# A change to a kernel

A Trainium2 kernel in raw Bass. Each change is traced through the code before it is run; then its result is given, and at the end why.

## The inputs

From the reference program:

~~~python
kernel_name = 'mk_decoder_preln_d4_seqx_r8_38d19d'
~~~

The reference program's inputs, by name, type and shape:

~~~text
x: float32 [32, 64, 256]
ctx_2048: float32 [32, 64, 256]
mask_Bx1xSxS_fk0: float32 [32, 1, 64, 64]
L0_attn_Wq: float32 [256, 256]
L0_attn_bq: float32 [256]
L0_attn_Wk: float32 [256, 256]
L0_attn_bk: float32 [256]
L0_attn_Wv: float32 [256, 256]
L0_attn_bv: float32 [256]
L0_attn_Wo: float32 [256, 256]
L0_attn_bo: float32 [256]
L0_xattn_w: float32 [256]
L0_xattn_u: float32 [256]
L0_ffn_w_gate: float32 [1024, 256]
L0_ffn_w_up: float32 [1024, 256]
L0_ffn_w_down: float32 [256, 1024]
L1_attn_wq: float32 [256, 256]
L1_attn_wk: float32 [256, 64]
L1_attn_wv: float32 [256, 64]
L1_attn_wo: float32 [256, 256]
L1_xattn_Wq: float32 [256, 256]
L1_xattn_Wg: float32 [256, 256]
L1_xattn_bg: float32 [256]
L1_xattn_Wkv: float32 [512, 256]
L1_xattn_Wo: float32 [256, 256]
L1_ffn_w1: float32 [704, 256]
L1_ffn_w2: float32 [704, 256]
L1_ffn_w3: float32 [256, 704]
L2_attn_Win: float32 [1024, 256]
L2_attn_Wconv: float32 [512, 1, 4]
L2_attn_bconv: float32 [512]
L2_attn_Wx: float32 [160, 512]
L2_attn_Wdt: float32 [512, 128]
L2_attn_bdt: float32 [512]
L2_attn_Wout: float32 [256, 512]
L2_attn_A_log: float32 [512, 16]
L2_attn_D: float32 [512]
L2_xattn_Wq: float32 [256, 256]
L2_xattn_Wk: float32 [256, 256]
L2_xattn_Wv: float32 [256, 256]
L2_xattn_Wo: float32 [256, 256]
L2_xattn_gate: float32 [1, 32, 1, 1]
L2_ffn_gate_W_packed: int32 [2048, 128]
L2_ffn_gate_scales: float32 [2048, 8]
L2_ffn_up_W_packed: int32 [2048, 128]
L2_ffn_up_scales: float32 [2048, 8]
L2_ffn_down_W_packed: int32 [256, 1024]
L2_ffn_down_scales: float32 [256, 64]
L3_attn_Wqkv: float32 [8192, 256]
L3_attn_Wz: float32 [4096, 256]
L3_attn_Wb: float32 [32, 256]
L3_attn_Wa: float32 [32, 256]
L3_attn_conv_w: float32 [8192, 4]
L3_attn_dt_bias: float32 [32]
L3_attn_A_log: float32 [32]
L3_attn_norm_w: float32 [128]
L3_attn_Wout: float32 [256, 4096]
L3_xattn_decay: float32 []
L3_xattn_W_in: float32 [256, 256]
L3_xattn_b_in: float32 [256]
L3_xattn_W_out: float32 [256, 256]
L3_xattn_b_out: float32 [256]
L3_xattn_gamma: float32 [256]
L3_xattn_beta: float32 [256]
L3_ffn_gate_w: float32 [256, 32]
L3_ffn_wg: float32 [32, 256, 96]
L3_ffn_wu: float32 [32, 256, 96]
L3_ffn_wd: float32 [32, 96, 256]
L3_ffn_sg: float32 [256, 192]
L3_ffn_su: float32 [256, 192]
L3_ffn_sd: float32 [192, 256]
~~~

## The kernel

This version passes the check below. Parts that the changes do not touch are left out, as marked.

~~~python
from contextlib import ExitStack
import numpy as np
import concourse.bass as bass
from concourse import mybir
F32 = mybir.dt.float32
BF16 = mybir.dt.bfloat16
I32 = mybir.dt.int32
ALU = mybir.AluOpType
ACT = mybir.ActivationFunctionType
AX = mybir.AxisListType
P = 128
B, S, D = 32, 64, 256
TOK = B * S
NT = TOK // P
BPT = P // S
DC = D // P
CH = 512
NCH = TOK // CH
TPC = CH // P
# ... lines 20 to 28 left out
def bcm(ap, n):
    return ap.unsqueeze(1).broadcast_to([ap.shape[0], n, ap.shape[1]])
# ... lines 31 to 33 left out
    def sb(self, name, shape, dt=F32):
        return self.ctx.enter_context(self.nc.sbuf_tensor(f"{self.tag}_{name}", shape, dt))
# ... lines 36 to 46 left out
    xv = x.rearrange("(t b) s d -> (b s) t d", b=BPT)
# ... lines 48 to 57 left out
def row_stats(g, dve, tiles):
    dve.drain()
    for t in g.known[-1] if g.known else []:
        dve.bn_aggr(g.mv[:, t, :], g.st[:, t, :])
    for t in tiles:
        dve.bn_stats(g.st[:, t, :], g.X[:, t, :])
    g.known.append(list(tiles))
# ... lines 65 to 182 left out
def attention(nc, g, tag, norm, w, hd, scale, rope=False, bias=False, mask_dram=None, gate=None):
    H = D // hd
# ... lines 185 to 197 left out
        wo = s.sb("wo", [P, DC, D])
# ... lines 199 to 236 left out
        po = s.ps("po", [P, 2, D])
# ... lines 238 to 244 left out
        heads = lambda t: t.rearrange("p r (h k) -> p r h k", k=S)
        rows = lambda t: t.rearrange("p (c s) -> p c s", s=S)
        taken = {}
        def take(eng, sem, n=1):
            count = taken.setdefault(id(eng), {})
            count[sem] = count.get(sem, 0) + n
            eng.wait_ge(sem, count[sem])
# ... lines 252 to 273 left out
                def first():
                    inputs(0, 0)
                    keys(0, 0)
                    keys(1, 0) if NP == 1 else keys(0, 1)
                    keys(0, 0) if NP == 1 else keys(1, 0)
# ... lines 279 to 294 left out
                def project(i, wt, chunks, src, done, bank):
                    for n, c in enumerate(chunks):
                        for kc in range(DC):
                            mm = pe.matmul(bank[:, n * P:(n + 1) * P], wt[:, kc, c * P:(c + 1) * P],
                                           src[:, kc, i * P:(i + 1) * P], start=kc == 0, stop=kc == DC - 1)
                    mm.then_inc(done, 1)
# ... lines 301 to 793 left out
        py = s.ps("py", [P, D])
# ... lines 795 to 885 left out
                def silu(t):
                    act.wait_ge(gate_ready, t + 1)
                    if t >= 2:
                        act.wait_ge(h_ready, t - 1)
                    act.activation(e[t % 2][:, :].rearrange("p (a b) -> p a b", a=2), pg[:, :, 0:HW], ACT.Silu,
                                   scale=gs[:, 0, t:t + 1]).then_inc(e_ready, 1)
# ... lines 892 to 934 left out
                def gate(t):
                    pe.wait_ge(xqT_ready, t + 1)
                    if t == 0:
                        pe.wait_ge(wq_ready, 1)
                    else:
                        pe.wait_ge(e_ready, t)
                    wide(t, pg, wq[0], gate_ready)
# ... lines 942 to 990 left out
        wq, wg, wo = [s.sb(n, [P, DC, D]) for n in ("wq", "wg", "wo")]
# ... lines 992 to 1014 left out
        py = s.ps("py", [P, 2, D])
# ... lines 1016 to 1070 left out
                def project(n, h):
                    if h == 0:
                        pe.wait_ge(o_ready, 2 * n + 2)
                    if 2 * n + h:
                        pe.wait_ge(y_added, 2 * n + h)
                    for k in range(2):
                        t0 = (2 * h + k) * P
                        for c in range(DC):
                            mm = pe.matmul(py[:, k, :], oT[n % 2][:, c, t0:t0 + P], wo[:, c, :], start=c == 0, stop=c == DC - 1)
                    mm.then_inc(y_ready, 1)
# ... lines 1081 to 1215 left out
def l2_attn(nc, g, a):
    DI, N, K, R = 512, 16, 4, 128
    IC = DI // P
# ... lines 1219 to 1237 left out
        zs = [s.sb(f"zs{k}", [P, IC, CH]) for k in range(2)]
# ... lines 1239 to 1254 left out
        py = s.ps("py", [P, 2, CH])
# ... lines 1256 to 1266 left out
        tap = lambda k, c: vec[:, k, c:c + 1]
# ... lines 1268 to 1556 left out
def l2_ffn(nc, g, a):
    H, BW, NW, NIT = 2048, 256, 3, 3
    NBLK = H // BW
    W1 = 2 * NW * BW
    with ExitStack() as ctx:
# ... lines 1562 to 1585 left out
        py = s.ps("py", [P, 2, DC, CH])
# ... lines 1587 to 1595 left out
        before = [sum(u < k for u in units) for k in range(len(items) + 1)]
        turns = [k - before[k] for k in range(len(items) + 1)]
        flat3 = lambda t: t.rearrange("p a b c -> p (a b c)")
        with nc.Block() as block:
# ... lines 1600 to 1605 left out
            def _(pe):
# ... lines 1607 to 1620 left out
                def turn(k):
                    _, h, i = items[k]
                    pe.wait_ge(yt_ready, 2 * h + i + 1)
                    for half, bank in ((0, pg), (1, pu)):
                        for j in range(2):
                            for oc in range(DC):
                                t0 = (2 * half + j) * P
# ... lines 1628 to 1642 left out
            def _(act):
# ... lines 1644 to 1653 left out
                for k, x in enumerate(items):
# ... lines 1655 to 1663 left out
                    else:
                        _, h, i = x
                        act.wait_ge(sum_done, before[k] - 2 * (1 - i))
                        act.activation(yT[i][:, :, :], py[:, i, :, :], ACT.Copy).then_inc(yt_ready, 1)
                act.preload_act_table_set("natural_log_exp_and_others")
            @block.vector
            def _(dve):
# ... lines 1671 to 1687 left out
                def scales(b):
                    dve.wait_ge(sign_ready, b + 1)
                    both = sgn[:, :, :, :].rearrange("p a b c -> p a (b c)")
                    dve.tensor_tensor(both, both, bcm(scl[b % 2][:, :, :].rearrange("p b c -> p (b c)"), 2), ALU.mult).then_inc(scaled, 1)
# ... lines 1692 to 1694 left out
                def inner(k):
                    q = k % 2
                    dve.wait_ge(sq_ready, before[k] + 1)
                    dve.tensor_scalar(sq[q][:, :], sq[q][:, :], 0.044715, 1.0, ALU.mult, ALU.add)
                    dve.drain()
                    dve.tensor_tensor(sq[q][:, :], sq[q][:, :], pg[:, q, :], ALU.mult).then_inc(z_ready, 1)
# ... lines 1701 to 1713 left out
                for k, x in enumerate(items):
# ... lines 1715 to 1727 left out
                    else:
                        _, h, i = x
                        dve.wait_ge(tt_ready, turns[k] + 1)
                        for half, bank in ((0, pg), (1, pu)):
                            t0 = (2 * h + i) * TPC + 2 * half
                            xv = g.X[:, t0:t0 + 2, :]
# ... lines 1734 to 1736 left out
def l3_attn(nc, g, a):
    NKH, K, H = 16, 4, 32
    NS = TPC * 2
    NL = 6
    HB = S // 2
    NSTEP = NKH * NCH
# ... lines 1743 to 1745 left out
    with ExitStack() as ctx:
# ... lines 1747 to 1751 left out
        small = s.sb("small", [P, NL, HB])
# ... lines 1753 to 1759 left out
        layer_norm(nc, g, "3a", early=early)
        gg = s.sb("gg", [P, NT, H])
# ... lines 1762 to 1768 stand in the diff
        BL = s.sb("BL", [P, NS, HB])
        BD = s.sb("BD", [P, NS, HB])
        PT = [s.sb(f"PT{k}", [P, NS, S]) for k in range(3)]
        vv = [s.sb(f"vv{k}", [P, NS, P]) for k in range(3)]
# ... lines 1773 to 1775 left out
        gm = [s.sb(f"gm{k}", [P, NS, S]) for k in range(2)]
        cum = nc.dram_tensor("dn_cum", [BPT, H, NCH, TPC, S], F32, kind="Internal").ap()
        ee = [s.sb(f"ee{k}", [P, NS, S]) for k in range(2)]
        zs = [s.sb(f"zs{k}", [P, 2, CH]) for k in range(4)]
# ... lines 1780 to 1786 stand in the diff
        sqr = s.sb("sqr", [P, P])
        osq = s.sb("osq", [P, NS, P])
        cn = s.sb("cn", [P, NS, P])
        cT = s.sb("cT", [P, NS, P])
        zz = [s.sb(f"zz{k}", [P, NS * HB]) for k in range(2)]
        Mt = s.sb("Mt", [P, NS, S])
        eb = s.sb("eb", [P, NS, S])
        kp_ = s.sb("kp", [P, NS, S])
        kd = s.sb("kd", [P, TPC, S])
        b0 = s.sb("b0", [P, NS, HB])
        rk = s.sb("rk", [P, TPC])
        cc = s.sb("cc", [P, NS])
        oss = s.sb("oss", [P, NS])
        fo = s.sb("fo", [P, NS])
        bA, bB, bC, bD = [s.ps(f"b{n}", [P, CH]) for n in "ABCD"]
        pm = s.ps("pm", [P, 2, CH])
        po = s.ps("po", [P, 2, CH])
# ... lines 1804 to 1817 stand in the diff
        slots = lambda t: t.rearrange("p (n t) -> p n t", t=S)
        heads = lambda t: t.rearrange("p a (n d) -> p (a n) d", d=P)
        pairs = lambda t: t[:, :, :].rearrange("p (j h) t -> p j h t", h=2)
        two = lambda t: t[:, :].rearrange("p (j h) -> p j h", h=2)
        byhead = lambda t: t.rearrange("p (h j) -> p h j", h=2)
# ... lines 1823 to 1825 left out
        halves = lambda t: t.rearrange("p (n t) -> p n t", t=HB)
        ab = osq[:, :, :].rearrange("p a b -> p (a b)").rearrange("p (t h) -> p t h", t=NT)
        sp_ = sqq[:, :].rearrange("p (t h) -> p t h", t=NT)
        taken = {}
        def take(eng, sem, n=1):
            count = taken.setdefault(id(eng), {})
# ... lines 1832 to 1850 stand in the diff
                    if b == 0:
                        take(sp, cb_free)
                    sp.dma_start(cb[u][b * S:(b + 1) * S, :, :, :, :].rearrange("p h q j t -> p h (q j t)"),
                                 cum[b:b + 1, kh * 2:kh * 2 + 2, :, :, :].rearrange("b h q j t -> b h (q j t)").broadcast_to([S, 2, NCH * CH // 2])).then_inc(cb_loaded[u], 16)
                def load_wo(kh):
                    u = kh % 2
                    take(sp, wo_free)
                    sp.dma_start(flat(wo[u][:, :, :]), a["dn_w"][kh, :, WALL:WALL + 2 * D]).then_inc(wo_loaded[u], 16)
# ... lines 1859 to 1873 left out
                for i in range(NSTEP):
                    sp.wait_ge(g_ready, i + 1)
                    kh, q = i // NCH + 1, i % NCH
                    if q < 2 and 2 <= kh < NKH:
# ... lines 1878 to 1884 stand in the diff
                pe.wait_ge(c_loaded, nl)
                for t in range(NT):
                    for kc in range(DC):
                        mm = pe.matmul(po[:, t // 8, (t % 8) * 2 * H:(t % 8 + 1) * 2 * H], g.XT[:, kc, t * P:(t + 1) * P],
                                       wab[:, kc, :], start=kc == 0, stop=kc == DC - 1)
                mm.then_inc(ab_ready, 1)
                def running():
                    take(pe, gg_ready)
                    for q in range(NCH):
                        mm = pe.matmul(pm[:, 0, q * P:(q + 1) * P], gg[:, q * TPC:(q + 1) * TPC, :].rearrange("p j h -> p (j h)"), lt[:, :],
                                       start=True, stop=True)
                    mm.then_inc(cum_ready, 1)
                    pe.matmul(pm[:, 1, :], lt[:, :], gg[:, :, :].rearrange("p t h -> p (t h)"), start=True, stop=True).then_inc(cum_ready, 1)
                def project(i, gi, bank):
                    wp = w[i // NCH % 2][:, 0:WC].rearrange("p (c n) -> p c n", c=DC)
                    q = i % NCH
                    for kc in range(DC):
                        mm = pe.matmul(bank[:, :], wp[:, kc, gi * P:(gi + 1) * P], g.XT[:, kc, q * CH:(q + 1) * CH],
                                       start=kc == 0, stop=kc == DC - 1)
# ... lines 1904 to 1910 stand in the diff
                            mm = pe.matmul(bank[:, j * D:(j + 1) * D], g.XT[:, kc, t0:t0 + P], wz[:, kc, :],
                                           start=kc == 0, stop=kc == DC - 1)
                    mm.then_inc(zp_ready, 1)
                def values(h, bank):
                    for j in range(TPC):
                        mm = pe.transpose(bank[:, j * P:(j + 1) * P], cv[:, 2 + h, j * P:(j + 1) * P], g.ident[:, :])
                    mm.then_inc(vt_ready, 1)
                def quarters(bank, left, right):
                    for n in range(NS):
                        for q in range(4):
                            r = slice(q * HB, (q + 1) * HB)
                            mm = pe.matmul(bank[r, n * HB:(n + 1) * HB], left(n, r), right(n, r), start=True,
# ... lines 1923 to 1929 stand in the diff
                    else:
                        take(pe, upd_ready)
                    if l == 2:
                        take(pe, mb_ready)
# ... lines 1934 to 1936 left out
                    else:
                        for n in range(NS):
                            for b in range(BPT):
                                up, low = slice(b * S, b * S + HB), slice(b * S + HB, (b + 1) * S)
                                mm = pe.matmul(pm[low, 0, n * HB:(n + 1) * HB], BT[m % 2][up, n, HB:S],
                                               x[up, 1, n * HB:(n + 1) * HB], start=True, stop=True,
# ... lines 1943 to 1949 stand in the diff
                        quarters(pm[:, 1, :], lambda n, r: x[r, 0, n * HB:(n + 1) * HB],
                                 lambda n, r: zt[r, n * HB:(n + 1) * HB]).then_inc(px_ready, 1)
                    else:
                        for n in range(NS):
                            for b in range(BPT):
                                low = slice(b * S + HB, (b + 1) * S)
                                mm = pe.matmul(pm[low, 1, n * HB:(n + 1) * HB], x[low, 0, n * HB:(n + 1) * HB],
                                               zt[low, n * HB:(n + 1) * HB], start=True, stop=True,
                                               tile_position=(b * S + HB, b * S + HB))
                        mm.then_inc(p5_ready, 1)
# ... lines 1960 to 1974 stand in the diff
                                for b in range(BPT):
                                    at = 1 - b if h else b
                                    mm = pe.matmul(po[rowsof(at), h, j * S:(j + 1) * S], XF[rowsof(b), 2 * j + h, :],
# ... lines 1978 to 1993 stand in the diff
                            for h in range(2):
                                for b in range(BPT):
                                    at = 1 - b if h else b
                                    mm = pe.matmul(po[rowsof(b), h, j * P:(j + 1) * P], Mt[rowsof(at), h * TPC + j, :],
# ... lines 1998 to 2081 stand in the diff
                act.wait_ge(c_loaded, nl)
                act.activation(rw[:, 1, :], rw[:, 1, :], ACT.Exp)
                take(act, ab_ready)
                act.activation(flat(ab), flat(po[:, :, :]), ACT.Copy)
# ... lines 2086 to 2090 left out
                act.activation(sp_, sp_, ACT.Ln, bias=g.ones[:, 0:1]).then_inc(pre_ready, 1)
                def tap(i, gi, bank):
                    take(act, p_ready)
                    act.activation(acc[:, gi, :], bank[:, :], ACT.Copy,
                                   scale=w[i // NCH % 2][:, OT + gi * K + K - 1:OT + gi * K + K]).then_inc(tap_ready, 1)
                def silu(gi):
                    take(act, conv_ready)
                    act.activation(cv[:, gi, :], acc[:, gi, :], ACT.Silu).then_inc(silu_ready, 1)
                def silu_turned(gi):
                    take(act, conv_ready)
                    src = acc[:, gi, :].rearrange("p (j b t) -> p j b t", b=BPT, t=S)
                    dst = cv[:, gi, :].rearrange("p (j b t) -> p j b t", b=BPT, t=S)
                    for b in range(BPT):
                        last = act.activation(dst[:, :, 1 - b, :], src[:, :, b, :], ACT.Silu)
                    last.then_inc(silu_ready, 1)
                def copy_z(zt, sign=1.0):
                    take(act, z_ready)
# ... lines 2108 to 2114 stand in the diff
                    take(act, p5_ready)
                    act.drain()
                    for b in range(BPT):
                        low = slice(b * S + HB, (b + 1) * S)
                        last = act.activation(XF[low, :, 0:HB], halves(pm[low, 1, 0:NS * HB]), ACT.Copy)
                    last.then_inc(xf_ready, 1)
                def gate(i, half, bank):
                    take(act, zp_ready)
                    act.activation(zs[i % 4][:, half, :], bank[:, :], ACT.Silu).then_inc(zs_done, 1)
                def decays(i):
                    take(act, gm_ready)
                    act.activation(ee[i % 2][:, :, :], gm[i % 2][:, :, :], ACT.Exp).then_inc(ee_ready, 1)
                def values(i, h, bank):
                    take(act, vt_ready)
                    act.activation(vv[i % 3][:, h::2, :], bank[:, :].rearrange("p (j d) -> p j d", d=P), ACT.Copy).then_inc(vv_done, 1)
                def running():
                    take(act, cum_ready)
                    act.activation(flat(csT[:, :, :]), pm[:, 0, :], ACT.Copy)
                    act.drain().then_inc(turned_done, 1)
                    take(act, cum_ready)
                    act.activation(flat(cs[:, :, :]), pm[:, 1, :], ACT.Copy)
                    act.drain().then_inc(cum_done, 1)
                def roots(i):
                    take(act, ssk_ready)
                    act.activation(lk[:, :], ssk[i % 2][:, :], ACT.Ln)
                    act.drain()
                    act.activation(sk[i % 3][:, 0, :], lk[:, :], ACT.Exp, scale=0.5)
# ... lines 2142 to 2198 stand in the diff
                        roots(i)
                        if i == 0:
                            decays(0)
                        if i + 1 < NSTEP:
                            decays(i + 1)
                schedule(step)
            @block.gpsimd
            def _(pool):
                pool.wait_ge(c_loaded, nl)
                take(pool, cum_done, 1)
                def decays(i):
                    kh, q = i // NCH, i % NCH
                    if q == 0:
                        take(pool, cb_loaded[i // NCH % 2], 16 * BPT)
                    for h in range(2):
                        own = cs[:, q * TPC:(q + 1) * TPC, kh * 2 + h:kh * 2 + h + 1].broadcast_to([P, TPC, S])
                        last = pool.tensor_tensor(gm[i % 2][:, h::2, :], cb[i // NCH % 2][:, h, q, :, :], own, ALU.subtract)
                    if q == NCH - 1:
                        last.then_inc(cb_free, 1)
                    pool.drain()
                    pool.tensor_scalar(gm[i % 2][:, :, :], gm[i % 2][:, :, :], 0.0, None, ALU.min).then_inc(gm_ready, 1)
                def step(i):
# ... lines 2221 to 2225 left out
                    if i % NCH == 2:
                        take(pool, wo_loaded[i // NCH % 2], 16)
                        pool.tensor_scalar(wo[i // NCH % 2][:, :, :], wo[i // NCH % 2][:, :, :], nw[:, 0:1], None, ALU.mult).then_inc(wo_ready, 1)
                    take(pool, c_ready)
                    pool.tensor_tensor(eb[:, :, :], ee[i % 2][:, :, :], bc(cc[:, :], S), ALU.mult).then_inc(eb_ready, 1)
                    pool.drain()
                    pool.tensor_tensor(kp_[:, :, :], eb[:, :, :], bcm(msk[:, 0, :], NS), ALU.mult).then_inc(kp_ready, 1)
                    take(pool, bt_ready)
                    pool.tensor_tensor(BL[:, :, :], BT[i % 2][:, :, 0:HB], first_half.unsqueeze(2).broadcast_to([P, NS, HB]), ALU.mult)
                    pool.tensor_tensor(BD[:, :, :], BT[i % 2][:, :, HB:S], second_half.unsqueeze(2).broadcast_to([P, NS, HB]), ALU.mult)
                    pool.drain()
                    pool.tensor_tensor(BD[:, :, :], BD[:, :, :], BL[:, :, :], ALU.add)
# ... lines 2238 to 2246 stand in the diff
                            last.then_inc(mb1_ready, 1)
                    last.then_inc(mb_ready, 1)
                decays(0)
# ... lines 2250 to 2252 left out
            def _(dve):
                dve.wait_ge(c_loaded, nl)
                dve.sem_inc(y_added, 1)
# ... lines 2256 to 2265 left out
                dve.scalar_tensor_tensor(gg[:, :, :], gg[:, :, :], -1.0, bcm(rw[:, 1, :], NT), ALU.mult, ALU.mult).then_inc(gg_ready, 1)
                def conv(i, gi, bank):
# ... lines 2268 to 2273 left out
                        if n < K - 1:
                            dve.drain()
# ... lines 2276 to 2282 stand in the diff
                        dve.drain().then_inc(diag_ready, 1)
                    else:
# ... lines 2285 to 2324 stand in the diff
                    if new:
                        take(dve, g_ready)
                        dve.tensor_tensor(kd[:, :, :], kq[:, :, 0, :], bcm(ident64, TPC), ALU.mult)
                        dve.drain()
                        dve.tensor_reduce(rk[:, :], kd[:, :, :], AX.X, ALU.add)
                        dve.drain()
                        dve.tensor_scalar(ssk[i % 2][:, :], rk[:, :], 1e-6, None, ALU.add).then_inc(ssk_ready, 1)
                        dve.drain()
                        dve.reciprocal(rk[:, :], ssk[i % 2][:, :])
# ... lines 2334 to 2364 stand in the diff
        s = Scope(nc, g, ctx, "lk")
        wi = s.sb("wi", [P, DC, D])
        wo = s.sb("wo", [P, DC, D])
# ... lines 2368 to 2388 left out
        py = s.ps("py", [P, 2, TPC, D])
        (dexp, p_ready, xi_ready, scan_done, mr_ready, y_ready, y_done, stats_ready, rstd_ready, nm_ready, norm_ready, based,
         gained) = s.sem("dexp", "p_ready", "xi_ready", "scan_done", "mr_ready", "y_ready", "y_done", "stats_ready",
# ... lines 2392 to 2395 left out
        with nc.Block() as block:
            @block.tensor
            def _(pe):
# ... lines 2399 to 2407 left out
                def output(i):
# ... lines 2409 to 2415 left out
                    mm.then_inc(y_ready, 1)
# ... lines 2417 to 2558 left out
        py = s.ps("py", [P, TPC, CH])
# ... lines 2560 to 2648 left out
                def silu(m):
                    act.wait_ge(g_ready, m + 1)
                    if m >= 2:
                        act.wait_ge(hh_ready, m - 1)
                    act.activation(si[m % 2][:, :], pg[:, m % 2, :], ACT.Silu).then_inc(si_ready, 1)
# ... lines 2654 to 2723 left out
        g.X = s.sb("X", [P, NT, D])
# ... lines 2725 to 2729 left out
        g.ident = s.sb("ident", [P, P])
        g.ones = s.sb("ones", [P, P])
# ... lines 2732 to 2789 left out
    cv = i["L2_attn_Wconv"][:, 0, :]
# ... lines 2791 to 2796 left out
    wq, z, wo, cw = i["L3_attn_Wqkv"], i["L3_attn_Wz"], i["L3_attn_Wout"], i["L3_attn_conv_w"]
# ... lines 2798 to 2811 left out
    small = [p == t]
# ... lines 2813 to 2863 left out
~~~

## The check

Each version is built for the chip and then run in the instruction-level simulator with its race detector on. The run must end, and the outputs must be finite and agree with the reference within bounds. A version can fail by a data race, a semaphore race, a deadlock, NaN or inf, wrong values, a read of memory that it has not written, or a refusal by the build. The simulator fills memory that was never written with NaN and refuses most reads of bytes that still belong to an earlier tile.

## Change 1, to the kernel above

~~~diff
--- before.py
+++ after.py
@@ -1762,7 +1762,7 @@
         bt = s.sb("bt", [P, NT, H])
         w = [s.sb(f"w{k}", [P, WALL]) for k in range(2)]
         wo = [s.sb(f"wo{k}", [P, 2, D]) for k in range(2)]
-        XB = [s.sb(f"XB{k}", [P, 2, NS * HB]) for k in range(2)]
+        XB = [s.sb(f"XB{k}", [P, 2, NS * HB]) for k in range(3)]
         XF = s.sb("XF", [P, NS, S])
         mb = [s.sb(f"mb{k}", [P, NL - 2, NS * HB]) for k in range(2)]
         BT = [s.sb(f"BT{k}", [P, NS, S]) for k in range(2)]
@@ -1780,7 +1780,7 @@
         ssk = [s.sb(f"ssk{k}", [P, TPC]) for k in range(2)]
         lk = s.sb("lk", [P, TPC])
         sk = [s.sb(f"sk{k}", [P, 2, TPC]) for k in range(3)]
-        rb = [s.sb(f"rb{k}", [P, TPC]) for k in range(3)]
+        rb = [s.sb(f"rb{k}", [P, TPC]) for k in range(4)]
         xn = g.XN[:, :, :].rearrange("p a b -> p (a b)").rearrange("p (n t) -> p n t", t=CH)
         acc, cv = xn[:, 0:4, :], xn[:, 4:8, :]
         sqq = s.sb("sqq", [P, CH])
@@ -1804,14 +1804,14 @@
         (
             ab_ready, pre_ready, dn_ready, gg_ready, w0_loaded, w1_loaded, w_free, wo0_loaded, wo1_loaded, wo_free, wo_ready,
             p_ready, tap_ready, conv_ready, raw_free, silu_ready, zp_ready, zs_done, gm_ready, cum_ready, turned_done, cum_done, cum_stored, cb0_loaded, cb1_loaded, cb_free, ee_ready,
-            vt_ready, vv_done, g_ready, ssq_ready, sqr_ready, sst_ready, tq_done, ssk_ready, c_ready, eb_ready, kp_ready, bt_ready,
+            vt_ready, vv_done, g_ready, ssq_ready, sqr_ready, sst_ready, tq_done, ssk_ready, c_ready, pt_done, eb_ready, kp_ready, bt_ready,
             mb1_ready, mb_ready, turn_ready, xt_ready, xx_ready, z_ready, zz_ready, px_ready, upd_ready, diag_ready, p5_ready, xf_ready, sq_ready, mp_ready, mt_ready,
             o_ready, osq_ready, oss_ready, f_ready, cn_ready, ct_ready, cT_ready, y_ready, y_added
         ) = s.sem(
             "ab_ready", "pre_ready", "dn_ready", "gg_ready", "w0_loaded", "w1_loaded", "w_free", "wo0_loaded",
             "wo1_loaded", "wo_free", "wo_ready", "p_ready", "tap_ready", "conv_ready", "raw_free", "silu_ready", "zp_ready", "zs_done", "gm_ready",
             "cum_ready", "turned_done", "cum_done", "cum_stored", "cb0_loaded", "cb1_loaded", "cb_free", "ee_ready", "vt_ready", "vv_done", "g_ready", "ssq_ready", "sqr_ready", "sst_ready", "tq_done", "ssk_ready", "c_ready",
-            "eb_ready", "kp_ready", "bt_ready", "mb1_ready", "mb_ready", "turn_ready", "xt_ready", "xx_ready", "z_ready", "zz_ready",
+            "eb_ready", "kp_ready", "bt_ready", "pt_done", "mb1_ready", "mb_ready", "turn_ready", "xt_ready", "xx_ready", "z_ready", "zz_ready",
             "px_ready", "upd_ready", "diag_ready", "p5_ready", "xf_ready", "sq_ready", "mp_ready", "mt_ready", "o_ready", "osq_ready", "oss_ready", "f_ready",
             "cn_ready", "ct_ready", "cT_ready", "y_ready", "y_added")
         w_loaded, wo_loaded, cb_loaded = [w0_loaded, w1_loaded], [wo0_loaded, wo1_loaded], [cb0_loaded, cb1_loaded]
@@ -1832,19 +1832,19 @@
             count[sem] = count.get(sem, 0) + n
             eng.wait_ge(sem, count[sem])
         def schedule(step):
-            for i in range(NSTEP + 3):
+            for i in range(NSTEP + 4):
                 step(i)
         with nc.Block() as block:
             @block.sync
             def _(sp):
-                sp.sem_inc(w_free, 2)
+                sp.sem_inc(w_free, 4)
                 sp.sem_inc(wo_free, 2)
                 sp.sem_inc(cb_free, 2)
                 HW = WALL // 2
                 def load_w(kh, half):
                     u = kh % 2
                     if half == 0:
-                        take(sp, w_free)
+                        take(sp, w_free, 2)
                     sp.dma_start(w[u][:, half * HW:(half + 1) * HW], a["dn_w"][kh, :, half * HW:(half + 1) * HW]).then_inc(w_loaded[u], 16)
                 def load_cb(kh, b):
                     u = kh % 2
@@ -1878,7 +1878,7 @@
                         load_w(kh, q)
                     if q >= 2 and kh + 1 < NKH:
                         load_cb(kh + 1, q - 2)
-                    if q == 2 and 2 <= kh < NKH:
+                    if q == 3 and 2 <= kh < NKH:
                         load_wo(kh)
             @block.tensor
             def _(pe):
@@ -1904,7 +1904,6 @@
                     mm.then_inc(p_ready, 1)
                 def gate(i, half, bank):
                     wz = w[i // NCH % 2][:, OZ:OT].rearrange("p (c n) -> p c n", c=DC)
-                    take(pe, raw_free)
                     for j in range(2):
                         t0 = (i % NCH * TPC + half * 2 + j) * P
                         for kc in range(DC):
@@ -1923,7 +1922,7 @@
                                            stop=True, tile_position=(q * HB, q * HB))
                     return mm
                 def level_z(m, l):
-                    x, lv = XB[m % 2], mb[m % 2]
+                    x, lv = XB[m % 3], mb[m % 2]
                     if l == 1:
                         take(pe, mb1_ready)
                         take(pe, xx_ready)
@@ -1943,7 +1942,7 @@
                                                tile_position=(b * S, b * S + HB))
                     mm.then_inc(z_ready, 1)
                 def level_x(m, l, zt):
-                    x = XB[m % 2]
+                    x = XB[m % 3]
                     if l > 1:
                         take(pe, turn_ready)
                     if l < NL - 1:
@@ -1960,15 +1959,78 @@
                 def first(i):
                     if i % NCH == 0:
                         take(pe, w_loaded[i // NCH % 2], 32)
-                    project(i, 0, bA)
+                    project(i, 0, bD)
                 def step(i):
-                    new, mid, late, old = i < NSTEP, 0 < i <= NSTEP, 1 < i <= NSTEP + 1, i >= 3
-                    o = i - 3
+                    new, mid, late = i < NSTEP, 0 < i <= NSTEP, 1 < i <= NSTEP + 1
+                    old, ending = 2 < i <= NSTEP + 2, i > 3
+                    o, e = i - 3, i - 4
                     even, odd = zz[i % 2], zz[(i + 1) % 2]
                     if i == 0:
                         first(0)
+                    if late:
+                        take(pe, zz_ready)
                     if old:
                         take(pe, xf_ready)
+                    if mid:
+                        level_z(i - 1, 1)
+                    if late:
+                        level_x(i - 2, 3, even)
+                    if new:
+                        project(i, 1, bB)
+                        if i:
+                            take(pe, vv_done, 2)
+                        project(i, 2, bC)
+                    if i == 0:
+                        running()
+                    if ending:
+                        take(pe, cn_ready)
+                        for n in range(NS):
+                            mm = pe.transpose(po[:, n // 4, (n % 4) * P:(n % 4 + 1) * P], cn[:, n, :], g.ident[:, :])
+                        mm.then_inc(ct_ready, 1)
+                    if mid:
+                        take(pe, zz_ready)
+                    if late:
+                        level_z(i - 2, 4)
+                    if mid:
+                        level_x(i - 1, 1, odd)
+                    if ending:
+                        take(pe, cT_ready)
+                        if e % NCH == 0:
+                            take(pe, wo_ready)
+                        for j in range(TPC):
+                            for h in range(2):
+                                mm = pe.matmul(po[:, j // 2, (j % 2) * D:(j % 2 + 1) * D], cT[:, h * TPC + j, :],
+                                               wo[e // NCH % 2][:, h, :], start=h == 0, stop=h == 1)
+                        mm.then_inc(y_ready, 1)
+                    if late:
+                        take(pe, zz_ready)
+                    if mid:
+                        level_z(i - 1, 2)
+                    if late:
+                        level_x(i - 2, 4, even)
+                    if new:
+                        project(i, 3, bA)
+                        take(pe, raw_free)
+                        take(pe, silu_ready, 2)
+                        for j in range(TPC):
+                            for b in range(BPT):
+                                t0 = j * P + b * S
+                                mm = pe.matmul(bD[b * S:(b + 1) * S, j * P:(j + 1) * P], cv[:, 0, t0:t0 + S],
+                                               cv[:, 0:2, t0:t0 + S], start=True, stop=True, tile_position=(0, b * S))
+                        mm.then_inc(g_ready, 1)
+                        take(pe, raw_free, 2)
+                        take(pe, sq_ready)
+                        for j in range(TPC):
+                            mm = pe.matmul(bC[j * 32:(j + 1) * 32, 0:P], g.ones[:, 0:32], sqq[:, j * P:(j + 1) * P], start=True,
+                                           stop=True, tile_position=(0, j * 32))
+                        mm.then_inc(ssq_ready, 1)
+                    if mid:
+                        take(pe, zz_ready)
+                    if late:
+                        level_z(i - 2, 5)
+                    if mid:
+                        level_x(i - 1, 2, odd)
+                    if old:
                         take(pe, y_added)
                         for j in range(TPC):
                             for h in range(2):
@@ -1978,16 +2040,18 @@
                                                    PT[o % 3][rowsof(b), 2 * j + h, :], start=True, stop=True,
                                                    tile_position=(b * S, at * S))
                         mm.then_inc(mp_ready, 1)
+                    if new:
+                        take(pe, sqr_ready)
+                        pe.transpose(bC[:, P:2 * P], sqr[:, :], g.ident[:, :]).then_inc(sst_ready, 1)
+                        gate(i, 0, bB)
+                        take(pe, tq_done)
+                        gate(i, 1, bC)
                     if late:
                         take(pe, zz_ready)
                     if mid:
-                        level_z(i - 1, 1)
+                        level_z(i - 1, 3)
                     if late:
-                        level_x(i - 2, 3, even)
-                    if new:
-                        if i:
-                            take(pe, tq_done)
-                        project(i, 1, bB)
+                        level_x(i - 2, 5, even)
                     if old:
                         take(pe, mt_ready)
                         for j in range(TPC):
@@ -1998,84 +2062,16 @@
                                                    vv[o % 3][rowsof(at), 2 * j + h, :], start=True, stop=True,
                                                    tile_position=(at * S, b * S))
                         mm.then_inc(o_ready, 1)
-                    if mid:
-                        take(pe, zz_ready)
-                    if late:
-                        level_z(i - 2, 4)
-                    if mid:
-                        level_x(i - 1, 1, odd)
-                    if new:
-                        if i:
-                            take(pe, vv_done)
-                        project(i, 2, bC)
-                    if i == 0:
-                        running()
-                    if new:
-                        take(pe, raw_free)
-                        project(i, 3, bA)
-                    if late:
-                        take(pe, zz_ready)
-                    if mid:
-                        level_z(i - 1, 2)
-                    if late:
-                        level_x(i - 2, 4, even)
-                    if new:
-                        gate(i, 0, bB)
-                        take(pe, silu_ready, 2)
-                        for j in range(TPC):
-                            for b in range(BPT):
-                                t0 = j * P + b * S
-                                mm = pe.matmul(bD[b * S:(b + 1) * S, j * P:(j + 1) * P], cv[:, 0, t0:t0 + S],
-                                               cv[:, 0:2, t0:t0 + S], start=True, stop=True, tile_position=(0, b * S))
-                        mm.then_inc(g_ready, 1)
-                    if mid:
-                        take(pe, zz_ready)
-                    if late:
-                        level_z(i - 2, 5)
-                    if mid:
-                        level_x(i - 1, 2, odd)
-                    if new:
-                        gate(i, 1, bC)
-                    if old:
-                        take(pe, cn_ready)
-                        for n in range(NS):
-                            mm = pe.transpose(po[:, n // 4, (n % 4) * P:(n % 4 + 1) * P], cn[:, n, :], g.ident[:, :])
-                        mm.then_inc(ct_ready, 1)
+                    if i + 1 < NSTEP:
+                        take(pe, pt_done)
+                        first(i + 1)
                     if new:
                         take(pe, raw_free)
                         take(pe, silu_ready)
                         values(0, bA)
-                        take(pe, sq_ready)
-                        take(pe, zs_done)
-                        for j in range(TPC):
-                            mm = pe.matmul(bB[j * 32:(j + 1) * 32, 0:P], g.ones[:, 0:32], sqq[:, j * P:(j + 1) * P], start=True,
-                                           stop=True, tile_position=(0, j * 32))
-                        mm.then_inc(ssq_ready, 1)
-                    if late:
-                        take(pe, zz_ready)
-                    if mid:
-                        level_z(i - 1, 3)
-                    if late:
-                        level_x(i - 2, 5, even)
-                    if new:
                         take(pe, silu_ready)
-                        take(pe, zs_done)
+                        take(pe, zs_done, 2)
                         values(1, bC)
-                    if old:
-                        take(pe, cT_ready)
-                        if o % NCH == 0:
-                            take(pe, wo_ready)
-                        for j in range(TPC):
-                            for h in range(2):
-                                mm = pe.matmul(po[:, j // 2, (j % 2) * D:(j % 2 + 1) * D], cT[:, h * TPC + j, :],
-                                               wo[o // NCH % 2][:, h, :], start=h == 0, stop=h == 1)
-                        mm.then_inc(y_ready, 1)
-                    if new:
-                        take(pe, sqr_ready)
-                        pe.transpose(bB[:, P:2 * P], sqr[:, :], g.ident[:, :]).then_inc(sst_ready, 1)
-                    if i + 1 < NSTEP:
-                        take(pe, vv_done)
-                        first(i + 1)
                 schedule(step)
             @block.scalar
             def _(act):
@@ -2108,7 +2104,7 @@
                     act.activation(zt[:, :], pm[:, 0, 0:NS * HB], ACT.Copy, scale=sign).then_inc(zz_ready, 1)
                 def diagonal(m):
                     take(act, diag_ready)
-                    x = halves(XB[m % 2][:, 1, :])
+                    x = halves(XB[m % 3][:, 1, :])
                     act.activation(XF[:, :, 0:HB], x, ACT.Copy)
                     act.activation(XF[:, :, HB:S], x, ACT.Copy, scale=second_half)
                 def corner():
@@ -2142,57 +2138,63 @@
                     for b in range(BPT):
                         act.activation(sk[i % 3][rowsof(1 - b), 1, :], lk[rowsof(b), :], ACT.Exp, scale=0.5)
                 def step(i):
-                    new, mid, late, old = i < NSTEP, 0 < i <= NSTEP, 1 < i <= NSTEP + 1, i >= 3
+                    new, mid, late = i < NSTEP, 0 < i <= NSTEP, 1 < i <= NSTEP + 1
+                    old, ending = 2 < i <= NSTEP + 2, i > 3
                     even, odd = zz[i % 2], zz[(i + 1) % 2]
-                    if new:
-                        tap(i, 0, bA)
+                    if i == 0:
+                        tap(0, 0, bD)
                     if mid:
                         copy_z(odd)
                     if new:
                         tap(i, 1, bB)
+                        tap(i, 2, bC)
+                    if i == 0:
+                        running()
+                    if ending:
+                        take(act, ct_ready)
+                        act.activation(cT[:, :, :], heads(po[:, :, :]), ACT.Copy).then_inc(cT_ready, 1)
+                    if late:
+                        copy_z(even)
+                    if new:
+                        act.preload_act_table_set("silu_and_others")
+                        silu(0)
+                        silu(1)
+                        act.drain()
+                        act.activation(sqq[:, :], cv[:, 1, :], ACT.Square).then_inc(sq_ready, 1)
+                    if mid:
+                        copy_z(odd)
+                    if new:
+                        silu(2)
+                        tap(i, 3, bA)
+                        take(act, ssq_ready)
+                        act.activation(sqr[:, :], bC[:, 0:P], ACT.Copy).then_inc(sqr_ready, 1)
+                    if late:
+                        copy_z(even, -1.0)
+                        if old:
+                            take(act, mp_ready)
+                        diagonal(i - 2)
+                    if new:
+                        gate(i, 0, bB)
+                        gate(i, 1, bC)
+                        if i % NCH == NCH - 1:
+                            act.sem_inc(w_free, 1)
+                        silu_turned(3)
+                    if mid:
+                        copy_z(odd)
+                    if late:
+                        corner()
                     if old:
                         take(act, o_ready)
                         act.activation(osq[:, :, :], heads(po[:, :, :]), ACT.Square).then_inc(osq_ready, 1)
-                    if late:
-                        copy_z(even)
                     if new:
-                        tap(i, 2, bC)
-                    if i == 0:
-                        running()
+                        act.preload_act_table_set("natural_log_exp_and_others")
                     if old:
                         take(act, oss_ready)
                         act.activation(fo[:, :], fo[:, :], ACT.Ln)
                         act.drain()
                         act.activation(fo[:, :], fo[:, :], ACT.Exp, scale=-0.5).then_inc(f_ready, 1)
-                    if new:
-                        act.preload_act_table_set("silu_and_others")
-                        silu(0)
-                        silu(1)
-                        tap(i, 3, bA)
-                    if mid:
-                        copy_z(odd)
-                    if new:
-                        act.drain()
-                        act.activation(sqq[:, :], cv[:, 1, :], ACT.Square).then_inc(sq_ready, 1)
-                        gate(i, 0, bB)
-                        silu(2)
-                    if late:
-                        diagonal(i - 2)
-                        copy_z(even, -1.0)
-                    if new:
-                        gate(i, 1, bC)
-                    if old:
-                        take(act, ct_ready)
-                        act.activation(cT[:, :, :], heads(po[:, :, :]), ACT.Copy).then_inc(cT_ready, 1)
-                    if new:
-                        silu_turned(3)
-                        act.preload_act_table_set("natural_log_exp_and_others")
-                        take(act, ssq_ready)
-                        act.activation(sqr[:, :], bB[:, 0:P], ACT.Copy).then_inc(sqr_ready, 1)
-                    if mid:
-                        copy_z(odd)
-                    if late:
-                        corner()
+                    if i + 1 < NSTEP:
+                        tap(i + 1, 0, bD)
                     if new:
                         values(i, 0, bA)
                         values(i, 1, bC)
@@ -2238,9 +2240,9 @@
                     pool.drain()
                     pool.tensor_tensor(b0[:, :, :], BD[:, :, :], bcm(small[:, 1, :], NS), ALU.mult)
                     pool.drain()
-                    if i >= 2:
+                    if i >= 3:
                         take(pool, xf_ready)
-                    pool.tensor_tensor(halves(XB[i % 2][:, 0, :]), b0[:, :, :], bcm(small[:, 0, :], NS), ALU.add).then_inc(xt_ready, 1)
+                    pool.tensor_tensor(halves(XB[i % 3][:, 0, :]), b0[:, :, :], bcm(small[:, 0, :], NS), ALU.add).then_inc(xt_ready, 1)
                     for l in range(1, NL - 1):
                         last = pool.tensor_tensor(halves(mb[i % 2][:, l - 1, :]), BD[:, :, :], bcm(small[:, 1 + l, :], NS), ALU.mult)
                         if l == 1:
@@ -2276,7 +2278,7 @@
                     last.then_inc(raw_free, 1)
                     dve.drain().then_inc(conv_ready, 1)
                 def update(m, l):
-                    x = XB[m % 2]
+                    x = XB[m % 3]
                     take(dve, px_ready)
                     dve.tensor_tensor(x[:, 1, :], x[:, 1, :], pm[:, 1, 0:NS * HB], ALU.add).then_inc(upd_ready, 1)
                     if l == NL - 2:
@@ -2285,40 +2287,37 @@
                         dve.drain()
                     dve.transpose(x[:, 0, :], x[:, 1, :]).then_inc(turn_ready, 1)
                 def step(i):
-                    new, mid, late, old = i < NSTEP, 0 < i <= NSTEP, 1 < i <= NSTEP + 1, i >= 3
-                    o = i - 3
+                    new, mid, late = i < NSTEP, 0 < i <= NSTEP, 1 < i <= NSTEP + 1
+                    old, ending = 2 < i <= NSTEP + 2, i > 3
+                    o, e = i - 3, i - 4
                     kh, q = i // NCH, i % NCH
-                    if old:
-                        take(dve, mp_ready)
-                        dve.tensor_tensor(Mt[:, :, :].rearrange("p (h j) t -> p h j t", h=2),
-                                          po[:, :, 0:TPC * S].rearrange("p h (j t) -> p h j t", t=S),
-                                          sk[o % 3][:, :, :].unsqueeze(3).broadcast_to([P, 2, TPC, S]), ALU.mult).then_inc(mt_ready, 1)
-                    if new:
-                        conv(i, 0, bA)
-                    if late:
-                        update(i - 2, 3)
-                    if new:
-                        conv(i, 1, bB)
-                    if mid:
-                        update(i - 1, 1)
-                    if old:
-                        take(dve, osq_ready)
-                        dve.tensor_reduce(oss[:, :], osq[:, :, :], AX.X, ALU.add)
-                        dve.drain()
-                        dve.scalar_tensor_tensor(byhead(fo[:, :]), byhead(oss[:, :]), 1.0 / P, bcm(rb[o % 3][:, :], 2), ALU.mult,
-                                                 ALU.add).then_inc(oss_ready, 1)
-                    if new:
-                        conv(i, 2, bC)
-                    if late:
-                        update(i - 2, 4)
-                    if old:
+                    if ending:
                         take(dve, f_ready)
                         for h in range(2):
                             for j in range(TPC):
                                 n = h * TPC + j
                                 last = dve.scalar_tensor_tensor(cn[:, n, :], heads(po[:, :, :])[:, n, :], fo[:, n:n + 1],
-                                                                heads(zs[o % 4][:, :, :])[:, 2 * j + h, :], ALU.mult, ALU.mult)
+                                                                heads(zs[e % 4][:, :, :])[:, 2 * j + h, :], ALU.mult, ALU.mult)
                         last.then_inc(cn_ready, 1)
+                    if late:
+                        update(i - 2, 3)
+                    if new:
+                        conv(i, 0, bD)
+                        conv(i, 1, bB)
+                    if mid:
+                        update(i - 1, 1)
+                    if new:
+                        conv(i, 2, bC)
+                    if ending:
+                        take(dve, y_ready)
+                        xv = g.X[:, e % NCH * TPC:(e % NCH + 1) * TPC, :]
+                        dve.tensor_tensor(xv, xv, po[:, :, :].rearrange("p a (n d) -> p (a n) d", d=D), ALU.add).then_inc(y_added, 1)
+                        if e // NCH == NKH - 1:
+                            row_stats(g, dve, range(e % NCH * TPC, (e % NCH + 1) * TPC))
+                        if e % NCH == NCH - 1:
+                            dve.sem_inc(wo_free, 1)
+                    if late:
+                        update(i - 2, 4)
                     if i == 0:
                         dve.reciprocal(bt[:, :, :], bt[:, :, :])
                     kq = bD[:, :].rearrange("p (j w t) -> p j w t", w=2, t=S)
@@ -2334,31 +2333,33 @@
                         dve.drain()
                         dve.tensor_tensor(two(cc), bt[:, q * TPC:(q + 1) * TPC, kh * 2:kh * 2 + 2], bc(rk[:, :], 2),
                                           ALU.mult).then_inc(c_ready, 1)
-                        conv(i, 3, bA)
                     if mid:
                         update(i - 1, 2)
+                    if old:
+                        take(dve, mp_ready)
+                        dve.tensor_tensor(Mt[:, :, :].rearrange("p (h j) t -> p h j t", h=2),
+                                          po[:, :, 0:TPC * S].rearrange("p h (j t) -> p h j t", t=S),
+                                          sk[o % 3][:, :, :].unsqueeze(3).broadcast_to([P, 2, TPC, S]), ALU.mult).then_inc(mt_ready, 1)
                     if new:
+                        take(dve, sst_ready)
+                        dve.tensor_scalar(rb[i % 4][:, :], bC[:, P:2 * P:32], 1e-6, 128e-6, ALU.add, ALU.mult).then_inc(tq_done, 1)
                         take(dve, eb_ready)
                         dve.tensor_tensor(pairs(BT[i % 2]), kq[:, :, 0, :].unsqueeze(2).broadcast_to([P, TPC, 2, S]), pairs(eb),
                                           ALU.mult).then_inc(bt_ready, 1)
+                        conv(i, 3, bA)
+                        if q == NCH - 1:
+                            dve.sem_inc(w_free, 1)
                         take(dve, kp_ready)
                         dve.tensor_tensor(pairs(PT[i % 3]), kq[:, :, 1, :].unsqueeze(2).broadcast_to([P, TPC, 2, S]),
-                                          pairs(kp_), ALU.mult)
+                                          pairs(kp_), ALU.mult).then_inc(pt_done, 1)
                         take(dve, xt_ready)
-                        dve.transpose(XB[i % 2][:, 1, :], XB[i % 2][:, 0, :]).then_inc(xx_ready, 1)
+                        dve.transpose(XB[i % 3][:, 1, :], XB[i % 3][:, 0, :]).then_inc(xx_ready, 1)
                     if old:
-                        take(dve, y_ready)
-                        xv = g.X[:, o % NCH * TPC:(o % NCH + 1) * TPC, :]
-                        dve.tensor_tensor(xv, xv, po[:, :, :].rearrange("p a (n d) -> p (a n) d", d=D), ALU.add).then_inc(y_added, 1)
-                        if o // NCH == NKH - 1:
-                            row_stats(g, dve, range(o % NCH * TPC, (o % NCH + 1) * TPC))
-                        if o % NCH == NCH - 1:
-                            dve.sem_inc(wo_free, 1)
-                    if new:
-                        take(dve, sst_ready)
-                        dve.tensor_scalar(rb[i % 3][:, :], bB[:, P:2 * P:32], 1e-6, 128e-6, ALU.add, ALU.mult).then_inc(tq_done, 1)
-                        if q == NCH - 1:
-                            dve.sem_inc(w_free, 1)
+                        take(dve, osq_ready)
+                        dve.tensor_reduce(oss[:, :], osq[:, :, :], AX.X, ALU.add)
+                        dve.drain()
+                        dve.scalar_tensor_tensor(byhead(fo[:, :]), byhead(oss[:, :]), 1.0 / P, bcm(rb[o % 4][:, :], 2), ALU.mult,
+                                                 ALU.add).then_inc(oss_ready, 1)
                 schedule(step)
 def l3_xattn(nc, g, a):
     with ExitStack() as ctx:
~~~

### Trace

1. Hunks in order.
 - Buffers: `XB` goes from 2 to 3 slots and `rb` from 3 to 4.
 - Semaphores: `pt_done` is added, at a different place in the name tuple than in the string list.
 - Schedule: `NSTEP + 4` trips.
 - SP: `w_free` starts at 4 and is taken by 2; `load_wo` moves to `q == 3`.
 - PE: `gate` loses its `raw_free` wait. Step is reordered: projection 0 goes to `bD`, ssq and its transpose go to `bC`, cn transposes and the y matmul come one trip later (`e = i - 4`).
 - ACT: step is reordered, `tap(i + 1, 0, bD)` moves to the end of step i, `act.sem_inc(w_free, 1)` is new.
 - Pool: `xf_ready` is taken from `i >= 3`.
 - DVE: step is reordered, and `pt_done` and an earlier `w_free` increment appear.

2. Semaphore list. `pt_done` is the 37th target, while its string stands after "bt_ready". Both lists gain one entry, so each Python variable still gets one distinct semaphore; only the labels of four are permuted. Harmless.

3. Space. `XB` adds 2·256·4 = 2048 bytes and `rb` 16 bytes per partition. The growth is small and the total cannot be formed from the printed lines.

4. `bD`. Can `first(i+1)` overwrite G of step i while DVE reads `kq`? The readers are kd, BT and PT, in DVE order; PT carries `pt_done` and PE takes it before `first(i + 1)`. One increment per new step, one take per `i + 1 < NSTEP`. G(i+1) then overwrites `bD` after `take(pe, raw_free)`, which is conv 0, itself after tap 0. Closed.

5. `raw_free` counts. conv increments run 0, 1, 2, 3. PE takes 1 before G (`bD`), 2 before ssq (`bC`, and `bB` for gate 0), 1 before `values(0, bA)`. Four per step, so removing the wait in `gate` leaves the count balanced and `gate(i, 0, bB)` still follows conv 1.

6. `bB`, `bC` and `bA` across steps.
 - `project(i+1, 1, bB)` follows `take(pe, zs_done, 2)`.
 - `project(i, 2, bC)` follows `take(pe, vv_done, 2)`, and so does `project(i, 3, bA)`.
 - Inside `bC`: ssq, `sqr_ready` (ACT has read), transpose, `tq_done` (DVE has read), gate 1, `zs_done`, values 1.
 No two engines meet in a bank.

7. `po`. At i = 3 the first mp takes `y_added` = 1 from the initial increment. At i = 4 it needs 2, from e = 0, which DVE gives in step 4 after `y_ready`. The chain is o(i), osq, `oss_ready`, `f_ready`, cn in step i+1, `cn_ready`, transposes, `ct_ready`, `cT_ready`, y, `y_added`, mp, `mt_ready`, o. Every write follows the last reader. `f_ready` increments in steps 3..NSTEP+2 and is taken in 4..NSTEP+3.

8. Ring slots at lag 3 or 4.
 - `zs[e % 4]` is read in step e+4, when ACT writes the same slot. ACT gate waits `zp_ready`, whose PE matmul stands after `take(pe, cn_ready)`. Closed.
 - `PT[i % 3]` is written by DVE after its own `mp_ready` take. Closed.
 - `vv[i % 3]` and `sk[i % 3]` are written by ACT after `take(act, o_ready)`, which follows `mt_ready`, hence the Mt read of `sk`. Closed.
 - `rb[i % 4]` is written in step i before the read of `rb[o % 4]`, o = i-3: different slots.

9. `mb` and `BT` keep two slots while Pool no longer waits for m = i-2 through `xf_ready`. Does Pool overwrite `mb[i % 2]` while `level_z(i - 2, 4)` reads it? Pool writes after `take(pool, bt_ready)` of step i. DVE sets that after `take(dve, sst_ready)`, a PE transpose issued after `level_z(i - 2, 4)` and `level_z(i - 2, 5)`. The Trainium skill states that MATMULs complete in program order, so those reads are over. The BT write sits behind the same wait. `BT` reads by Pool from step i-2 end before `xt_ready`. Closed.

10. `XB[i % 3]`: Pool at i = 3 takes `xf_ready` 1, which is m = 0's corner, after `p5_ready` and after diagonal on ACT. All readers of that slot are done; DVE's write of row 1 follows `xt_ready`.

11. `XF`. diagonal(i-2) writes it after `take(act, mp_ready)`, which covers PE's read for o = i-3. That take is under both late and old: steps 3..NSTEP+1, matching the mp of the same step. PE takes `xf_ready` at the head of the next step. Closed.

12. Level chain. z order per step is z1, z4, z2, z5, z3; ACT copies odd, even, odd, even(-1), odd. px and upd order is 3, 1, 4, 2 on both sides; turn takes x3, x4, x2, x5 match updates (i-2,2), (i-2,3), (i-1,1), (i-2,4). At i = 1 the z(0,3) copy is taken at the head of step 2; at NSTEP+1 only late blocks run and the counts stay equal. Lines 1934–1936 are left out and unchanged.

13. Deadlock, a middle step.
 - cn needs `f_ready` of step i-1.
 - PE: z1/x3, projections 1 and 2, transposes, x1, y, x4, projection 3.
 - ACT's silu(2) needs conv 2, which needs update(i-1,1), which needs x1: earlier on PE.
 - ssq needs sq and conv 2; tap 3 follows projection 3.
 - mp needs `y_added`, DVE's item before update(i-2,4).
 - ACT's mp wait comes after copying z5, so PE's next zz take is met.
 - `sst_ready` follows mp on PE, as DVE's takes do.
 - silu_turned needs conv 3, reached by DVE after eb. ACT's `oss_ready` needs DVE's last item, after kp and `xt_ready`; Pool needs DVE's `c_ready` and `bt_ready`, the ee of the previous step and `xf_ready` of step i-1.
 - tap(i+1,0) needs `first(i + 1)`, gated by `pt_done`. values follow on PE.
 No cycle.

14. `w_free`. kh = 0 and 1 use 2 and 4. kh = 2 needs 6: ACT after step 3's gate 1, DVE after step 3's conv 3. ACT's increment is behind its `zp_ready` waits, so PE's reads are done. conv ends in `dve.drain()`, and its tap wait covers ACT's scale read. Can ACT's step-7 increment stand in for DVE's step 3? ACT cannot reach step 7 before DVE leaves step 3, because its `oss_ready` wait lies between. `tap(i+1, 0)` reads new weights only after `p_ready`, behind PE's `w_loaded` take.

15. `wo`. load_wo(2) at i = 7 needs `wo_free` 3, given by e = 3 in step 7 before that step's G matters to DVE. Pool rescales at i = 10; PE reads for e = 8 at i = 12. No stall.

16. Weighing. The riskiest access is Pool's write of two-slot `mb` without the old `xf_ready` wait; `take(dve, sst_ready)` ahead of `bt_ready` closes it. The two-engine `w_free` count is next and is also ordered. No fault was found, so the forecast is a pass, with some doubt for the lines left out.

Verdict before the run: it passes the check (chance of passing: 88 in 100).

### Result

The version deadlocked.

~~~text
DeadlockException: Deadlock detected!
simulate(): machine quiescent with 24 timeline(s) still parked — deadlock:
  core 0 I-21686: parked on SemWait { wait: SyncWait { sync_type: semaphore, id: 221, ant_name: Some("dn_g_ready"), wait_mode: sem_ge_imm, wait_value: Some(2), wait_reg: None }, receive_overhead_ns: 0 }
  core 0 I-21937: parked on SemWait { wait: SyncWait { sync_type: semaphore, id: 214, ant_name: Some("dn_eb_ready"), wait_mode: sem_ge_imm, wait_value: Some(1), wait_reg: None }, receive_overhead_ns: 29 }
  core 0 I-47956: parked on SemWait { wait: SyncWait { sync_type: semaphore, id: 191, ant_name: Some("dn_conv_ready"), wait_mode: sem_ge_imm, wait_value: Some(4), wait_reg: None }, receive_overhead_ns: 8 }
[cut]
~~~

## Trying a fix

The printed waits: SP needs `g_ready` 2, from step 1; DVE needs `eb_ready` 1, in step 0; ACT needs `conv_ready` 4, its `silu_turned(3)` in step 0. The rest is cut. Change 1 moved `conv(i, 3, bA)` behind `take(dve, eb_ready)`. Pool makes `eb` from `ee[0]`, likely taking `ee_ready` in left-out lines 2221-2225. ACT writes `ee[0]` only in `decays(0)`, behind `silu_turned(3)`. So ACT waits for DVE, DVE for Pool, Pool for ACT. Step 13's "ee of the previous step" does not exist at i = 0; later steps get theirs from `decays(i + 1)`. The repair must issue `decays(0)` before `silu_turned(3)`. Directly after `running()` its inputs can arrive and the Exp table is still in use; undoing the conv move would give up part of the new schedule.

~~~diff
--- before.py
+++ after.py
@@ -2151,4 +2151,5 @@
                     if i == 0:
                         running()
+                        decays(0)
                     if ending:
                         take(act, ct_ready)
@@ -2200,6 +2201,4 @@
                         values(i, 1, bC)
                         roots(i)
-                        if i == 0:
-                            decays(0)
                         if i + 1 < NSTEP:
                             decays(i + 1)
~~~

`decays(0)` now waits only for Pool's first `gm_ready`, which needs `cum_done` and the first `cb` load, both fed by `running()`. Pool can then give `eb_ready`, DVE reaches conv 3, and ACT passes `silu_turned(3)`. The counts of `gm_ready` and `ee_ready` keep their order, and no buffer grows. The remaining risk is SP's left-out order before its loop, or a later race that the early stop hid. Chance of passing: 85 in 100.

The patched version passed the check.

The pass bears out the ring through `decays(0)`; the patched version was not run on a chip. The patch cures it; in trip 0 ACT waits for `gm_ready` before `silu(0)`. "DVE needs `eb_ready` 1" is false as a reading of the message: that label belongs to `pt_done`, PE's take, and DVE's own wait on `eb_ready` is not printed. "`ee[0]` only in `decays(0)`": `decays(i + 1)` in later odd trips writes it too. "Must" is too strong: an earlier trip-0 conv 3, with `decays(0)` before the tap, also serves.

## Why change 1 failed

Each engine stream waits in order, so a producer that stands behind a wait for its own result never runs; the code's order decides the case.

Trip 0 held a second ring, which the try did not name: `tap(i + 1, 0, bD)` also precedes `decays(0)` and needs `first(1)`, gated by `pt_done`, which needs `kp_ready`, hence `eb`. With `decays(0)` directly after `running()`, both rings are open. Placed between `silu_turned(3)` and the tap, it would open this second ring alone.

Before change 1, conv 3 preceded the `eb_ready` wait and no next-step tap preceded `decays(0)`.

A chip would hang too; the Trainium skill's page "Debugging Trainium Hangs" names unsatisfiable semaphore waits as a hang cause.

The trace in hindsight. Step 13 went wrong by tracing a middle step alone. It had already written that conv 3 is "reached by DVE after eb", that silu_turned needs conv 3, and that `tap(i+1,0)` is gated by `pt_done`. Both rings lacked only the place of `decays(0)`. Running ACT's list for i = 0 would have shown it behind `silu_turned(3)` and the tap.

"No cycle" and step 16's forecast of a pass fall with it. Step 2 was right that the permuted names are harmless labels, and its remark is what makes the message readable. The recounts in steps 14 and 15 hold: `w_free` reaches 6 for kh = 2, and `load_wo(2)` falls at i = 7. The patched version leaves these lines as they were.

To carry over. When a reordering moves waits in a software pipeline whose first trip produces its own input under `if i == 0`, trace trip 0 for every engine to the end, and check that this producer does not stand behind a wait that needs its result.
